# A change to a kernel

A Trainium2 kernel in raw Bass. Each change is traced through the code before it is run; then its result is given, and at the end why.

## The inputs

From the reference program:

~~~python
kernel_name = 'mk_hybrid_d1_jaxref_r4_0b1111'
~~~

The reference program's inputs, by name, type and shape:

~~~text
L0_attn_a_x: float32 [8, 512, 256]
L0_attn_a_Win: float32 [256, 512]
L0_attn_a_bin_: float32 [512]
L0_attn_a_Bp: float32 [512, 16]
L0_attn_a_Cp: float32 [16, 512]
L0_attn_a_Dp: float32 [512]
L0_attn_a_Wout: float32 [512, 256]
L0_attn_a_bout: float32 [256]
L0_attn_b_context: float32 [2, 512, 256]
L0_attn_b_Wqkvu: float32 [1024, 256]
L0_attn_b_bqkvu: float32 [1024]
L0_attn_b_Wout: float32 [256, 256]
L0_attn_b_bout: float32 [256]
L0_attn_b_theta: float32 [16, 1, 16]
L0_attn_b_ln_w: float32 [256]
L0_attn_b_ln_b: float32 [256]
L0_ffn_Wg: float32 [256, 8]
L0_ffn_bg: float32 [8]
L0_ffn_We: float32 [8, 256, 256]
L0_ffn_be: float32 [8, 256]
~~~

## The kernel

This version passes the check below. Parts that the changes do not touch are left out, as marked.

~~~python
from contextlib import ExitStack
import numpy as np
import concourse.bass as bass
from concourse import mybir
ALU = mybir.AluOpType
ACT = mybir.ActivationFunctionType
AX = mybir.AxisListType
F32 = mybir.dt.float32
F32R = mybir.dt.float32r
BF16 = mybir.dt.bfloat16
U32 = mybir.dt.uint32
I32 = mybir.dt.int32
P = 128
B, L, D = 8, 512, 256
T = L // P
KD = D // P
DI = 512
MI = DI // P
DS = 16
DH = 16
# ... lines 21 to 27 stand in the diff
LPAD = 16
DECAY = 0.9
EPS = 1e-5
SENTINEL = -3.0e38
TWO_PI_1, TWO_PI_2 = 6.28125, 0.0019350051879882812
TWO_PI_3 = float(2 * np.pi - TWO_PI_1 - TWO_PI_2)
# ... lines 34 to 36 left out
def columns(*widths):
    at, out = 0, {}
    for name, w in widths:
        out[name] = (at, at + w)
        at += w
    return out, at
CON, CON_W = columns(("ident", P), ("mask", P), ("pos", L), ("before", P), ("expert", NE), ("first", NE), ("lane", 1),
                     ("place", B * T), ("tile", TILES), ("sel2", 2))
PAR, PAR_W = columns(("bin", MI), ("dp", MI), ("bp", MI * DS), ("cp", MI * DS), ("bq", KD), ("bu", KD), ("theta", KD),
                     ("lnw", KD), ("lnb", KD), ("bg", NE), ("wg", KD * NE))
ROWS, ROWS_W = columns(("bkv", 2 * D), ("bout", D), ("bo", D))
def shape_constants():
    c = np.zeros((P, CON_W), np.float32)
    c[:, slice(*CON["ident"])] = np.eye(P)
    c[:, slice(*CON["mask"])] = np.kron(np.eye(P // DH), np.ones((DH, DH)))
    c[:, slice(*CON["pos"])] = np.arange(L)[None, :]
    c[0:2, slice(*CON["sel2"])] = [[0, 1], [1, -1]]
    c[:, slice(*CON["before"])] = np.triu(np.ones((P, P)), 1)
    c[:, slice(*CON["expert"])] = np.arange(NE)[None, :]
    c[:, slice(*CON["first"])] = np.arange(NE)[None, :] * ROOM * P
    c[:, slice(*CON["lane"])] = np.arange(P)[:, None]
    c[:, slice(*CON["place"])] = 2 * (np.arange(B * T)[None, :] * P + np.arange(P)[:, None]) + 1
    c[:, slice(*CON["tile"])] = np.arange(TILES)[None, :]
    return c
def build(nc, x, consts, params, win, wout, wqkvu, wo, we, be2, rows2, slots, chosen, out):
    with ExitStack() as ctx:
        def sb(name, shape, dt=F32):
            return ctx.enter_context(nc.sbuf_tensor(name, shape, dt))
        def sem(name):
            return ctx.enter_context(nc.semaphore(name))
        X = sb("X", [P, B * T, D])
        con, par = sb("con", [P, CON_W]), sb("par", [P, PAR_W])
        ident, head_mask, pos, expert, first_slot, lane, place, tile = (
            con[:, slice(*CON[n])] for n in ("ident", "mask", "pos", "expert", "first", "lane", "place", "tile"))
        sel2 = CON["sel2"][0]
        bin_s, dp_s, bq_s, bu_s, theta_s, lnw_s, lnb_s, bg_s, wg_s = (
            par[:, slice(*PAR[n])] for n in ("bin", "dp", "bq", "bu", "theta", "lnw", "lnb", "bg", "wg"))
        win_h, win_l = sb("win_h", [P, KD, DI], F32R), sb("win_l", [P, KD, DI], F32R)
        wq_h, wq_l = sb("wq_h", [P, KD, 4 * D], F32R), sb("wq_l", [P, KD, 4 * D], F32R)
        we_h, we_l = sb("we_h", [P, KD, NE * D], F32R), sb("we_l", [P, KD, NE * D], F32R)
        be_rows, rows = sb("be_rows", [2, NE * D], F32R), sb("rows", [2, ROWS_W], F32R)
        ones_f, ones2 = sb("ones_f", [2, P]), sb("ones2", [2, P], F32R)
        wout_s, wo_s = sb("wout_s", [P, MI, D]), sb("wo_s", [P, KD, D])
        bc_s, g_s = sb("bc_s", [P, MI * DS]), sb("g_s", [P, MI])
        decay, minus_half = sb("decay", [P, L]), sb("minus_half", [P, T])
        cosT, sinT = sb("cosT", [P, KD, L]), sb("sinT", [P, KD, L])
        cosN, sinN = sb("cosN", [P, T, D]), sb("sinN", [P, T, D])
        stats, mv = sb("stats", [P, T, 6]), sb("mv", [P, T, 2])
        veps, rstd = sb("veps", [P, T]), sb("rstd", [P, T])
        XN = sb("XN", [P, T, D])
        XH, XL = sb("XH", [P, KD, L], F32R), sb("XL", [P, KD, L], F32R)
        work = sb("work", [P, 12 * 1024])
        def part(k, n, w):
            return work[:, k * 1024:k * 1024 + n * w].rearrange("p (n w) -> p n w", n=n)
        XI, XG, SG = part(0, MI, L), part(2, MI, L), part(4, MI, L)
        Y = [part(6, MI, L), part(8, MI, L)]
        SQ, QC, QS = part(0, KD, L), part(1, KD, L), part(2, KD, L)
        KS, KC, KSN, V = part(3, T, D), part(4, T, D), part(5, T, D), part(6, T, D)
        KVM = part(7, 2 * KD, P)
# ... lines 96 to 104 stand in the diff
        be_raw = work[0:2, 10 * 1024:12 * 1024]
        wq_raw = [cosN[:].rearrange("p t d -> p (t d)"), sinN[:].rearrange("p t d -> p (t d)")]
        rows_raw = cosT[0:2, :, :].rearrange("p k l -> p (k l)")
        rstats, rmv = sb("rstats", [P, T, 6]), sb("rmv", [P, T, 2])
        rveps, rrstd = sb("rveps", [P, T]), sb("rrstd", [P, T])
        XNR = [sb(f"XNR{i}", [P, T, ROW]) for i in range(2)]
        XT = sb("XT", [P, KD, L])
        LGX, M8, MIX = sb("LGX", [P, T, LPAD]), sb("M8", [P, T, 8]), sb("MIX", [P, T, 8], U32)
        EI, GAP = sb("EI", [P, T, 2]), sb("GAP", [P, T])
        MASK, BOTH = sb("MASK", [P, T, 2, NE], BF16), sb("BOTH", [P, T, NE], BF16)
        POS, PICK, SLOT = sb("POS", [P, T, NE]), sb("PICK", [P, T, 2, NE]), sb("SLOT", [P, T, 2])
        IDX = [sb(f"IDX{i}", [P, 2 * T], U32) for i in range(2)]
        before, ones_b = sb("before", [P, P], BF16), sb("ones_b", [P, P], BF16)
        NEXT = sb("NEXT", [P, NE])
        PAD = sb("PAD", [P, ROW])
        PADI = sb("PADI", [P, NE], U32)
        CNT, NT, CI, ones_e = sb("CNT", [P, NE]), sb("NT", [P, NE]), sb("CI", [P, NE]), sb("ones_e", [P, NE])
# ... lines 122 to 133 stand in the diff
        ld_we = [sem("ld_we0"), sem("ld_we1")]
        fills_p, fills_v = sem("fills_p"), sem("fills_v")
        win_hi, win_lo, wq_hi, wq_lo, we_hi, we_lo = (
            sem(n) for n in ("win_hi", "win_lo", "wq_hi", "wq_lo", "we_hi", "we_lo"))
        rows_hi, rows_a, rows_done, bc_done, g_done = (sem(n) for n in ("rows_hi", "rows_a", "rows_done", "bc_done", "g_done"))
        before_done = sem("before_done")
        arg_step, arg_done, trig_done, trig_t, trig_n = (sem(n) for n in ("arg_step", "arg_done", "trig_done", "trig_t", "trig_n"))
        st_done, mv_done, rs_add, rs_done = sem("st_done"), sem("mv_done"), sem("rs_add"), sem("rs_done")
        xn_done, t_done, hi_done, lo_done = sem("xn_done"), sem("t_done"), sem("hi_done"), sem("lo_done")
        a_win, a_silu, a_xg, a_scan, a_y, a_out, a_x1 = (
            sem("a_" + n) for n in ("win", "silu", "xg", "scan", "y", "out", "x1"))
        r_st, r_mv, r_add, r_rs, r_xn, r_t, r_xt, r_logit, r_lg, r_m8, r_mi, r_ei, r_gap = (
            sem("r_" + n) for n in ("st", "mv", "add", "rs", "xn", "t", "xt", "logit", "lg", "m8", "mi", "ei", "gap"))
        r_mask, r_both, r_cols, r_row, r_rank, r_pos, r_next, r_pick, r_slot, r_idx = (
# ... lines 148 to 155 stand in the diff
        final1 = [sem(f"final{i}") for i in range(B)]
        b_kv, b_ks, b_v, b_kc, b_q, b_sq, b_qc, b_qs, b_u, b_ut, b_outer, b_kvm = (
            sem("b_" + n) for n in ("kv", "ks", "v", "kc", "q", "sq", "qc", "qs", "u", "ut", "outer", "kvm"))
        b_o, b_ost, b_omv, b_oadd, b_ors, b_on, b_ot, b_ona, b_z, b_out, b_x3 = (
            sem("b_" + n) for n in ("o", "ost", "omv", "oadd", "ors", "on", "ot", "ona", "z", "out", "x3"))
        stored = sem("stored")
        LN_A, LN_B = 0, 1
        def after_first(b):
            return not isinstance(b, int) or b > 0
        wait_value = [nc.vector.alloc_register("wait_value"), nc.gpsimd.alloc_register("wait_value")]
        def wait_apart(engine, semaphore, value):
            if not isinstance(value, int):
                engine.reg_mov(wait_value[engine is nc.gpsimd], value)
                value = wait_value[engine is nc.gpsimd]
            engine.wait_ge(fills_p if engine is nc.gpsimd else fills_v, 2)
            engine.wait_ge(semaphore, value)
        def mm3(pe, acc, pairs, more=False):
            n = len(pairs)
            for i, (ah, al, bh, bl) in enumerate(pairs):
                pe.matmul(acc, ah, bh, start=(i == 0), stop=False)
                pe.matmul(acc, ah, bl, start=False, stop=False)
                last = pe.matmul(acc, al, bh, start=False, stop=(i == n - 1 and not more))
            return last
        def row(name):
            return rows[:, slice(*ROWS[name])]
        def two_tiles(b, h):
            return X[:, bass.ds(b * T + 2 * h, 2), :]
# ... lines 183 to 186 left out
        def _(sp):
            xt = x.rearrange("b (t p) d -> p (b t) d", p=P)
            ot = out.rearrange("b (t p) d -> p (b t) d", p=P)
            sp.dma_start(X[:, 0:T, :], xt[:, 0:T, :]).then_inc(ld_x0, 16)
            sp.dma_start(con[:, :], consts).then_inc(ld_con, 16)
            sp.dma_start(par[:, :], params).then_inc(ld_par, 16)
            sp.dma_start(X[:, T:, :], xt[:, T:, :]).then_inc(ld_x, 16)
            sp.dma_start(wout_s[:], wout.rearrange("(m p) n -> p m n", p=P)).then_inc(ld_wout, 16)
            sp.dma_start(wo_s[:], wo.rearrange("(k p) n -> p k n", p=P)).then_inc(ld_wo, 16)
            for e in range(NE):
                if e >= 2:
                    sp.wait_ge(we_lo, e - 1)
                sp.dma_start(we_raw[e % 2], we.rearrange("(k p) n -> p k n", p=P)[:, :, e * D:(e + 1) * D]).then_inc(ld_we[e % 2], 16)
# ... lines 200 to 220 stand in the diff
                for parity in range(2):
                    sp.wait_ge(r_scattered[parity], 16 * 2 * T * (B // 2) * (f + 1))
                sp.wait_ge(padded, 16 * NE * (f + 1))
# ... lines 224 to 236 stand in the diff
            sp.wait_ge(stored, 16 * B)
        @block.tensor
        def _(pe):
            def transposes(b, p):
                q = p * B + b
                pe.wait_ge(xn_done, q + 1)
                if p or after_first(b):
                    pe.wait_ge(lo_done, q * KD)
                for c in range(KD):
                    for t in range(T):
                        last = pe.transpose(TB[c][:, t * P:(t + 1) * P], XN[:, t, c * P:(c + 1) * P], ident)
                    last.then_inc(t_done, 1)
            def win_products(b):
                pe.wait_ge(lo_done, b * KD + KD)
                for m in range(MI):
                    if after_first(b) or m >= 2:
                        pe.wait_ge(a_silu, b * MI + m - 1)
                    mm3(pe, GB[m % 2], [(win_h[:, k, m * P:(m + 1) * P], win_l[:, k, m * P:(m + 1) * P],
                                     XH[:, k, :], XL[:, k, :]) for k in range(KD)]).then_inc(a_win, 1)
            def wout_products(b, y, h):
                if h == 0:
                    pe.wait_ge(a_y, b * MI + MI)
                if after_first(b):
                    pe.wait_ge(a_x1, (b - 1) * 2 + h + 1)
                for t in (2 * h, 2 * h + 1):
                    acc = GB[4 + h][:, (t % 2) * D:(t % 2 + 1) * D]
                    for m in range(MI):
                        pe.matmul(acc, y[:, m, t * P:(t + 1) * P], wout_s[:, m, :], start=(m == 0), stop=False)
                    last = pe.matmul(acc, ones2[:, :], row("bout"), start=False, stop=True)
                last.then_inc(a_out, 1)
            def route_transposes(b, f, parity):
                r = f * B + b
                pe.wait_ge(r_xn, r + 1)
                if f or after_first(b):
                    pe.wait_ge(r_next, r)
                    pe.wait_ge(r_logit, r)
                for c in range(KD):
                    for t in range(T):
                        last = pe.transpose(GB[2 + c][:, t * P:(t + 1) * P], XNR[parity][:, t, c * P:(c + 1) * P], ident)
# ... lines 276 to 284 left out
            def route_ranks(b, f):
# ... lines 286 to 288 left out
                pe.matmul(GB[3][:, 0:T * NE], before[:, :], both, start=True, stop=False)
                for u in range(1, T):
                    pe.matmul(GB[3][:, u * NE:T * NE], ones_b[:, :], both[:, 0:(T - u) * NE], start=False, stop=(u == T - 1))
                for u in range(T):
                    last = pe.matmul(GB[3][:, T * NE:(T + 1) * NE], ones_b[:, :], both[:, u * NE:(u + 1) * NE],
# ... lines 294 to 318 left out
            with pe.Fori(0, (B - 4) // 2) as i:
                a_body(i * 2 + 1, 1, True, True, True)
                a_body(i * 2 + 2, 0, True, True, True)
            a_body(B - 3, 1, True, True, True)
            a_body(B - 2, 0, True, False, True)
            a_body(B - 1, 1, False, False, True)
# ... lines 325 to 370 stand in the diff
            pe.wait_ge(we_lo, B)
            pe.wait_ge(rows_done, 2)
            experts(0)
            pe.wait_ge(trig_done, 2 * KD)
            pe.wait_ge(e_lo, TILES // 2)
            for i, tab in enumerate((cosT, sinT)):
                if i:
                    pe.wait_ge(trig_n, 2)
                for t in range(T):
                    for c in range(KD):
                        last = pe.transpose(TB[t // 2][:, (t % 2) * D + c * P:(t % 2) * D + (c + 1) * P],
                                            tab[:, c, t * P:(t + 1) * P], ident)
# ... lines 383 to 385 left out
            def kv_products(b, tiles):
                for t in tiles:
# ... lines 388 to 390 left out
                    elif after_first(b):
                        pe.wait_ge(b_ut, (b - 1) * KD + t + 1)
                    mm3(pe, GB[t % 2], [(XH[:, k, t * P:(t + 1) * P], XL[:, k, t * P:(t + 1) * P],
                                         wq_h[:, k, D:3 * D], wq_l[:, k, D:3 * D]) for k in range(KD)], more=True)
                    pe.matmul(GB[t % 2], ones2[:, :], row("bkv"), start=False, stop=True).then_inc(b_kv, 1)
            def feature_products(b, first_col, done):
                for m in range(KD):
# ... lines 398 to 402 left out
                    mm3(pe, GB[m], [(wq_h[:, k, col:col + P], wq_l[:, k, col:col + P], XH[:, k, :], XL[:, k, :])
# ... lines 404 to 406 left out
            def u_products(b):
                feature_products(b, 3 * D, b_u)
# ... lines 409 to 420 left out
            def attend(b):
# ... lines 422 to 424 left out
                for h in range(2):
                    for t in (2 * h, 2 * h + 1):
                        for c in range(KD):
                            at = (t % 2) * D + c * P
# ... lines 429 to 470 left out
            pe.wait_ge(e_y, TILES)
# ... lines 472 to 494 left out
        def _(act):
            def high_part(b, p, free, count):
# ... lines 497 to 499 left out
                for c in range(KD):
                    act.wait_ge(t_done, q * KD + c + 1)
                    act.activation(XH[:, c, :], TB[c], ACT.Copy).then_inc(hi_done, 1)
# ... lines 503 to 506 left out
            def route_copies(b, f):
                for c in range(KD):
                    act.wait_ge(r_t, (f * B + b) * KD + c + 1)
                    act.activation(XT[:, c, :], GB[2 + c], ACT.Copy).then_inc(r_xt, 1)
            def route_columns(b, f, parity):
                act.wait_ge(r_gap, f * B + b + 1)
                act.activation(XNR[parity][:, :, R_DW], GAP[:, :], ACT.Tanh, scale=0.5)
                act.activation(XNR[parity][:, :, R_TO], place[:, bass.ds(b * T, T)], ACT.Copy).then_inc(r_cols, 1)
            def silu(b, m):
# ... lines 516 to 518 left out
                act.activation(XI[:, m, :], GB[m % 2], ACT.Silu, bias=bin_s[:, m:m + 1]).then_inc(a_silu, 1)
            def scaled(b, m):
                act.wait_ge(a_silu, b * MI + m + 1)
                act.mul(XG[:, m, :], XI[:, m, :], g_s[:, m:m + 1]).then_inc(a_xg, 1)
# ... lines 523 to 528 left out
            def we_high(e, ring, count):
                act.wait_ge(ld_we[ring], count * 16)
                act.activation(we_h[:, :, bass.ds(e * D, D)], we_raw[ring], ACT.Copy).then_inc(we_hi, 1)
# ... lines 532 to 542 left out
            act.activation(win_h[:], win_raw, ACT.Copy).then_inc(win_hi, 1)
# ... lines 544 to 548 left out
            act.activation(rows[:, :], rows_raw, ACT.Copy).then_inc(rows_hi, 1)
            act.wait_ge(fills_p, 2)
            act.activation(ones2[:, :], ones_f[:, :], ACT.Copy).then_inc(rows_hi, 1)
            act.wait_ge(ld_con, 16)
            act.activation(before[:, :], con[:, slice(*CON["before"])], ACT.Copy).then_inc(before_done, 1)
            high_part(1, LN_A, a_win, MI)
            for k in range(KD):
                act.wait_ge(ld_wq[k], 16)
                act.activation(wq_h[:, k, :], wq_raw[k], ACT.Copy).then_inc(wq_hi, 1)
            a_body(0, 0, True, True, False, 1)
            with act.Fori(0, (B - 4) // 2) as i:
# ... lines 560 to 563 left out
            a_body(B - 1, 1, False, False, True, B // 2)
            route_copies(B - 1, 0)
            route_columns(B - 1, 0, 1)
            act.wait_ge(ld_be, 16)
            act.activation(be_rows[:, :], be_raw, ACT.Copy).then_inc(rows_hi, 1)
            act.wait_ge(arg_done, 1)
# ... lines 570 to 602 stand in the diff
                for h in range(2):
                    act.wait_ge(trig_t, 2 * i + h + 1)
                    act.activation(tab[:, 2 * h:2 * h + 2, :], bank2(TB[h]), ACT.Copy).then_inc(trig_n, 1)
            def kv_parts(b, tiles):
                for t in tiles:
                    act.wait_ge(b_kv, b * T + t + 1)
                    if after_first(b):
                        act.wait_ge(b_kc, b * 4)
                        act.wait_ge(b_outer, b)
                    act.activation(KS[:, t, :], GB[t % 2][:, 0:D], ACT.Silu).then_inc(b_ks, 1)
                    act.activation(V[:, t, :], GB[t % 2][:, D:2 * D], ACT.Copy).then_inc(b_v, 1)
            def q_part(b):
                for m in range(KD):
                    act.wait_ge(b_q, b * KD + m + 1)
                    if after_first(b):
                        act.wait_ge(b_qc, b * KD)
                        act.wait_ge(b_qs, b * KD)
                    act.activation(SQ[:, m, :], GB[m], ACT.Silu, bias=bq_s[:, m:m + 1]).then_inc(b_sq, 1)
            def u_part(b):
                for m in range(KD):
                    act.wait_ge(b_u, b * KD + m + 1)
                    if after_first(b):
                        act.wait_ge(b_z, b * KD)
                    act.activation(UT[:, m, :], GB[m], ACT.Identity, bias=bu_s[:, m:m + 1]).then_inc(b_ut, 1)
            def affine(b):
                for c in range(KD):
                    act.wait_ge(b_ot, b * KD + c + 1)
                    if after_first(b):
                        act.wait_ge(b_z, b * KD)
                    act.activation(ONA[:, c, :], TB[c], ACT.Identity, scale=lnw_s[:, c:c + 1],
# ... lines 633 to 662 left out
        def _(pool):
# ... lines 664 to 675 left out
            def scatter(b, f, parity):
# ... lines 677 to 681 left out
                for t in range(T):
                    for k in range(2):
                        j = 2 * t + k
                        pool.indirect_dma_start(out=slots, out_offset=bass.IndirectOffsetOnAxis(ap=IDX[parity][:, j:j + 1], axis=0),
                                                in_=XNR[parity][:, t, :], in_offset=None).then_inc(r_scattered[parity], 16)
            def we_low(e, ring):
                pool.wait_ge(we_hi, e + 1)
                cols = bass.ds(e * D, D)
                pool.tensor_tensor(we_l[:, :, cols], we_raw[ring], we_h[:, :, cols].bitcast(F32), ALU.subtract).then_inc(we_lo, 1)
            def pad_slots(f):
                pool.wait_ge(pad_idx, f + 1)
                for e in range(NE):
                    pool.indirect_dma_start(out=slots, out_offset=bass.IndirectOffsetOnAxis(ap=PADI[:, e:e + 1], axis=0),
                                            in_=PAD[:, :], in_offset=None).then_inc(padded, 16)
# ... lines 696 to 714 left out
            pool.memset(PAD[:, R_E1:R_E1 + 1], -1.0).then_inc(fills_p, 1)
            pool.memset(PAD[:, R_TO:R_TO + 1], NOWHERE).then_inc(fills_p, 1)
            pool.wait_ge(fills_p, 7)
            pool.dma_start(slots[NE * ROOM * P:, :].rearrange("(n p) w -> p n w", p=P),
                           PAD[:, :].unsqueeze(1).to_broadcast([P, NE, ROW])).then_inc(spare, 16)
# ... lines 720 to 723 left out
            a_body(1, 1, True, False, True)
            a_body(2, 0, True, True, True)
            with pool.Fori(1, (B - 4) // 2) as i:
                a_body(i * 2 + 1, 1, True, True, True)
                a_body(i * 2 + 2, 0, True, True, True)
            a_body(B - 3, 1, True, True, False)
# ... lines 730 to 749 stand in the diff
                pool.dma_start(X[:, bass.ds(b * T, T), :], by_choice[1][:, bass.ds(b * T, T), :], accum_op=ALU.add).then_inc(added1[b % 2], 16)
            def add_second(b):
                pool.wait_ge(added1[b % 2], (b // 2 + 1) * 16)
                if b >= 2:
                    pool.wait_ge(added2[b % 2], (b // 2) * 16)
                pool.dma_start(X[:, bass.ds(b * T, T), :], by_choice[0][:, bass.ds(b * T, T), :], accum_op=ALU.add).then_inc(added2[b % 2], 16)
            def q_parts(b):
                for c in range(KD):
                    pool.wait_ge(b_sq, b * KD + c + 1)
                    if after_first(b):
# ... lines 760 to 805 left out
        def _(dve):
# ... lines 807 to 826 left out
            def low_part(b, p):
                q = p * B + b
                for c in range(KD):
                    dve.wait_ge(hi_done, q * KD + c + 1)
                    dve.tensor_tensor(XL[:, c, :], TB[c], XH[:, c, :].bitcast(F32), ALU.subtract).then_inc(lo_done, 1)
# ... lines 832 to 848 left out
            def a_residual(b):
                for h in range(2):
                    dve.wait_ge(a_out, b * 2 + h + 1)
                    dve.tensor_tensor(two_tiles(b, h), bank2(GB[4 + h]), two_tiles(b, h), ALU.add).then_inc(a_x1, 1)
# ... lines 853 to 862 left out
            def route_normalise(b, f, parity):
# ... lines 864 to 867 left out
                for t in range(T):
                    last = dve.tensor_scalar(XNR[parity][:, t, 0:D], X[:, bass.ds(b * T + t, 1), :].squeeze(1), rmv[:, t, 0:1],
                                             rrstd[:, t:t + 1], ALU.subtract, ALU.mult)
                last.then_inc(r_xn, 1)
            def route_choice(b, f):
                r = f * B + b
                dve.wait_ge(r_logit, r + 1)
                dve.tensor_tensor(LGX[:, :, 0:NE], GB[2][:, 0:T * NE].rearrange("p (t e) -> p t e", t=T),
# ... lines 876 to 884 left out
                if f or after_first(b):
                    dve.wait_ge(r_cols, r)
                dve.tensor_tensor(GAP[:, :], M8[:, :, 0], M8[:, :, 1], ALU.subtract).then_inc(r_gap, 1)
# ... lines 888 to 890 left out
                dve.tensor_tensor(MASK[:], expert.unsqueeze(1).unsqueeze(1).to_broadcast([P, T, 2, NE]),
                                  EI[:].unsqueeze(3).to_broadcast([P, T, 2, NE]), ALU.is_equal).then_inc(r_mask, 1)
                dve.wait_ge(r_mask, r + 1)
                dve.tensor_tensor(BOTH[:], MASK[:, :, 0, :], MASK[:, :, 1, :], ALU.add).then_inc(r_both, 1)
            def route_slots(b, f, parity):
                r = f * B + b
                dve.wait_ge(r_rank, r + 1)
                if after_first(b):
                    dve.wait_ge(r_next, r)
                elif f:
                    dve.wait_ge(tab_done, 1)
                dve.tensor_tensor(POS[:], GB[3][:, 0:T * NE].rearrange("p (t e) -> p t e", t=T),
                                  NEXT[:, :].unsqueeze(1).to_broadcast([P, T, NE]), ALU.add).then_inc(r_pos, 1)
                dve.wait_ge(r_pos, r + 1)
                dve.tensor_tensor(NEXT[:, :], NEXT[:, :], GB[3][:, T * NE:(T + 1) * NE], ALU.add).then_inc(r_next, 1)
                dve.tensor_tensor(PICK[:], MASK[:], POS[:].unsqueeze(2).to_broadcast([P, T, 2, NE]), ALU.mult).then_inc(r_pick, 1)
                dve.wait_ge(r_pick, r + 1)
                dve.tensor_reduce(SLOT[:], PICK[:], AX.X, ALU.add).then_inc(r_slot, 1)
                dve.wait_ge(r_cols, r + 1)
                dve.tensor_scalar(XNR[parity][:, :, R_W2], XNR[parity][:, :, R_DW], -0.5, 0.5, ALU.mult, ALU.add)
# ... lines 911 to 918 stand in the diff
                    dve.wait_ge(tab_step, steps[0])
                dve.wait_ge(r_next, (f + 1) * B)
                dve.tensor_scalar(PADI[:, :], NEXT[:, :], lane, None, ALU.add).then_inc(pad_idx, 1)
                step(dve.tensor_tensor(CNT[:, :], NEXT[:, :], first_slot, ALU.subtract))
                step(dve.tensor_scalar(CNT[:, :], CNT[:, :], float(P - 1), 1.0 / P, ALU.add, ALU.mult))
                step(dve.tensor_scalar(CNT[:, :], CNT[:, :], 0.5 / P - 0.5, ROUND, ALU.add, ALU.add))
                step(dve.tensor_scalar(NT[:, :], CNT[:, :], -ROUND, None, ALU.add))
                step(dve.tensor_tensor_scan(CI[:, :], ones_e[:, :], NT[:, :], 0.0, ALU.mult, ALU.add))
                step(dve.tensor_tensor(CMP, tile.unsqueeze(2).to_broadcast([P, TILES, NE]),
                                       CI[:, :].unsqueeze(1).to_broadcast([P, TILES, NE]), ALU.is_ge))
                step(dve.tensor_reduce(ET[:, :], CMP, AX.X, ALU.add))
                step(dve.tensor_tensor(CMP, CMP, NT[:, :].unsqueeze(1).to_broadcast([P, TILES, NE]), ALU.mult))
                step(dve.tensor_reduce(SKIP[:, :], CMP, AX.X, ALU.add))
                step(dve.tensor_tensor(RT[:, :], tile, SKIP[:, :], ALU.subtract))
                step(dve.scalar_tensor_tensor(out=RT[:, :], in0=ET[:, :], scalar=float(ROOM), in1=RT[:, :],
                                              op0=ALU.mult, op1=ALU.add))
                step(dve.tensor_scalar(EC[:, :], ET[:, :], float(NE - 1), None, ALU.min))
# ... lines 936 to 948 stand in the diff
            def a_body(b, parity, has1, has2, has3, routes):
                if routes:
                    route_moments(b - 1, 0)
                if has2:
                    normalise(b + 2, LN_A)
                if has1:
                    channels(b + 1, Y[1 - parity], (lambda: route_normalise(b - 1, 0, 1 - parity)) if routes else None)
                elif routes:
# ... lines 957 to 978 left out
            dve.tensor_tensor(bc_s[:, :], par[:, slice(*PAR["bp"])], par[:, slice(*PAR["cp"])], ALU.mult).then_inc(bc_done, 1)
            normalise(0, LN_A)
            dve.wait_ge(win_hi, 1)
            dve.tensor_tensor(win_l[:], win_raw, win_h[:].bitcast(F32), ALU.subtract).then_inc(win_lo, 1)
# ... lines 983 to 999 left out
            for k in range(KD):
                dve.wait_ge(wq_hi, k + 1)
                dve.tensor_tensor(wq_l[:, k, :], wq_raw[k], wq_h[:, k, :].bitcast(F32), ALU.subtract).then_inc(wq_lo, 1)
# ... lines 1003 to 1005 left out
            with dve.Fori(0, (B - 4) // 2) as i:
# ... lines 1007 to 1012 left out
            split_rows(1, be_rows, be_raw)
            def trig_arguments():
                steps = [0]
                def step(ins):
                    steps[0] += 1
                    ins.then_inc(arg_step, 1)
                def settle():
                    dve.wait_ge(arg_step, steps[0])
                for c in range(KD):
                    step(dve.tensor_scalar(th[:, c, :], pos, theta_s[:, c:c + 1], None, ALU.mult))
                settle()
                step(dve.tensor_scalar(whole[:, 0:KD, :], th, INV_TWO_PI, ROUND, ALU.mult, ALU.add))
                step(dve.tensor_scalar(turn[:, KD:, :], th, INV_TWO_PI, 0.25, ALU.mult, ALU.add))
                settle()
                step(dve.tensor_scalar(whole[:, KD:, :], turn[:, KD:, :], ROUND, None, ALU.add))
                settle()
                step(dve.tensor_scalar(whole, whole, -ROUND, None, ALU.add))
                settle()
                for s in range(2):
                    mine = slice(s * KD, (s + 1) * KD)
                    for i, of_2pi in enumerate((TWO_PI_1, TWO_PI_2, TWO_PI_3)):
                        step(dve.scalar_tensor_tensor(out=turn[:, mine, :], in0=whole[:, mine, :], scalar=-of_2pi,
                                                      in1=th if i == 0 else turn[:, mine, :], op0=ALU.mult, op1=ALU.add))
                        settle()
                step(dve.tensor_scalar(turn[:, KD:, :], turn[:, KD:, :], float(np.pi / 2), None, ALU.add))
# ... lines 1038 to 1075 stand in the diff
                if after_first(b):
                    dve.wait_ge(b_outer, b)
                for part_, tab in ((KC, cosN), (KSN, sinN)):
                    dve.tensor_tensor(part_[:, 2 * h:2 * h + 2, :], KS[:, 2 * h:2 * h + 2, :], tab[:, 2 * h:2 * h + 2, :],
                                      ALU.mult).then_inc(b_kc, 1)
            def q_parts(b):
                for c in range(KD):
                    dve.wait_ge(b_sq, b * KD + c + 1)
                    if after_first(b):
                        dve.wait_ge(b_o, b * 2)
                    dve.tensor_tensor(QC[:, c, :], SQ[:, c, :], cosT[:, c, :], ALU.mult).then_inc(b_qc, 1)
            def masked_sums(b):
                dve.wait_ge(b_outer, b + 1)
                if after_first(b):
                    dve.wait_ge(b_o, b * 2)
                dve.tensor_tensor(KVM, GB[5].rearrange("p (g n) -> p g n", g=2 * KD),
                                  head_mask.unsqueeze(1).to_broadcast([P, 2 * KD, P]), ALU.mult).then_inc(b_kvm, 1)
            def out_moments(b):
                for t in range(T):
                    if t % 2 == 0:
                        dve.wait_ge(b_o, b * 2 + t // 2 + 1)
                    last = dve.bn_stats(ostats[:, t, :], GB[4 + t // 2][:, (t % 2) * D:(t % 2 + 1) * D])
# ... lines 1098 to 1102 left out
            def out_normalise(b):
                dve.wait_ge(b_ors, b + 1)
                if after_first(b):
                    dve.wait_ge(b_ot, b * KD)
                for t in range(T):
                    last = dve.tensor_scalar(ON[:, t, :], GB[4 + t // 2][:, (t % 2) * D:(t % 2 + 1) * D], omv[:, t, 0:1],
                                             orstd[:, t:t + 1], ALU.subtract, ALU.mult)
                last.then_inc(b_on, 1)
            def gated(b):
                for c in range(KD):
                    dve.wait_ge(b_ona, b * KD + c + 1)
                    dve.wait_ge(b_ut, b * KD + c + 1)
                    if c == 0 and after_first(b):
                        dve.wait_ge(b_out, b * 2)
                    dve.tensor_tensor(ZT[:, c, :], UT[:, c, :], ONA[:, c, :], ALU.mult).then_inc(b_z, 1)
            def b_residual(b):
                for h in range(2):
                    dve.wait_ge(b_out, b * 2 + h + 1)
                    dve.tensor_tensor(two_tiles(b, h), bank2(GB[4 + h]), two_tiles(b, h), ALU.add).then_inc(b_x3, 1)
# ... lines 1122 to 1167 left out
def kernel(**inputs):
# ... lines 1169 to 1201 left out
    chosen = nc.dram_tensor("chosen", (2 * B * L, D), F32, kind="Internal").ap()
# ... lines 1203 to 1205 left out
~~~

## The check

Each version is built for the chip and then run in the instruction-level simulator with its race detector on. The run must end, and the outputs must be finite and agree with the reference within bounds. A version can fail by a data race, a semaphore race, a deadlock, NaN or inf, wrong values, a read of memory that it has not written, or a refusal by the build. The simulator fills memory that was never written with NaN and refuses most reads of bytes that still belong to an earlier tile.

## Change 1, to the kernel above

~~~diff
--- before.py
+++ after.py
@@ -21,7 +21,9 @@
 NE = 8
 ROOM = B * L // P + 1
 TILES = 2 * B * T + NE
-QUADS = TILES // 4
+AT_ONCE = 8
+PAIRS = AT_ONCE // 2
+ROUNDS = TILES // AT_ONCE
 ROW = 260
 R_W2, R_DW, R_E1, R_TO = D, D + 1, D + 2, D + 3
 NOWHERE = 1.0e6
@@ -96,9 +98,9 @@
         ON, ONA, UT, ZT = part(8, T, D), part(9, KD, L), part(10, KD, L), part(11, KD, L)
         ostats, omv = sb("ostats", [P, T, 6]), sb("omv", [P, T, 2])
         oveps, orstd = sb("oveps", [P, T]), sb("orstd", [P, T])
-        XR = work[:, 0:4 * ROW].rearrange("p (s w) -> p s w", s=4)
-        YO = part(2, 4, D)
-        EXH, EXL = [XH[:, i, :] for i in range(2)], [XL[:, i, :] for i in range(2)]
+        XR = work[:, 0:AT_ONCE * ROW].rearrange("p (s w) -> p s w", s=AT_ONCE)
+        YO = part(3, AT_ONCE, D)
+        EXH, EXL = ([whole_[:, i, :] for whole_ in parts for i in range(KD)] for parts in ((XH, win_h), (XL, win_l)))
         th, whole, turn = part(5, KD, L), part(6, 2 * KD, L), part(8, 2 * KD, L)
         we_raw = [part(10, KD, D), work[:, 10752:11264].rearrange("p (k d) -> p k d", k=KD)]
         win_raw = part(11, KD, DI)
@@ -122,12 +124,13 @@
         CMP = work[:, 4096:4096 + TILES * NE].rearrange("p (t e) -> p t e", e=NE)
         ET, SKIP, RT = sb("ET", [P, TILES]), sb("SKIP", [P, TILES]), sb("RT", [P, TILES])
         EC = sb("EC", [P, TILES])
-        RP_f, EP_f = sb("RP_f", [1, TILES // 2]), sb("EP_f", [1, QUADS])
-        RP, EP = sb("RP", [1, TILES // 2], I32), sb("EP", [1, QUADS], I32)
-        IND, GW, DEST = sb("IND", [P, 4]), sb("GW", [P, 4]), sb("DEST", [P, 4], U32)
+        RP_f, EP_f = sb("RP_f", [1, TILES // 2]), sb("EP_f", [1, ROUNDS])
+        RP, EP = sb("RP", [1, TILES // 2], I32), sb("EP", [1, ROUNDS], I32)
+        IND, GW, DEST = sb("IND", [P, AT_ONCE]), sb("GW", [P, AT_ONCE]), sb("DEST", [P, AT_ONCE], U32)
         ps = ctx.enter_context(nc.psum_tensor("ps", [P, 8, 512], F32))
         TB = [ps[:, 0, :], ps[:, 1, :]]
         GB = [ps[:, 2 + i, :] for i in range(6)]
+        ET4 = [TB[0], TB[1], GB[4], GB[5]]
         ld_con, ld_par, ld_x0, ld_x, ld_win, ld_wout = (sem("ld_" + n) for n in ("con", "par", "x0", "x", "win", "wout"))
         ld_wq = [sem("ld_wq0"), sem("ld_wq1")]
         ld_wo, ld_be, ld_rows = (sem("ld_" + n) for n in ("wo", "be", "rows"))
@@ -148,8 +151,8 @@
             sem("r_" + n) for n in ("mask", "both", "cols", "row", "rank", "pos", "next", "pick", "slot", "idx"))
         r_scattered = [sem("r_scattered0"), sem("r_scattered1")]
         tab_step, tab_done, pad_idx, padded, spare = (sem(n) for n in ("tab_step", "tab_done", "pad_idx", "padded", "spare"))
-        e_row = [sem(f"e_row{i}") for i in range(4)]
-        e_sent = [sem(f"e_sent{i}") for i in range(4)]
+        e_row = [sem(f"e_row{i}") for i in range(AT_ONCE)]
+        e_sent = [sem(f"e_sent{i}") for i in range(AT_ONCE)]
         e_t, e_hi, e_lo, e_mm, e_ind, e_gate1, e_gate, e_y = (
             sem("e_" + n) for n in ("t", "hi", "lo", "mm", "ind", "gate1", "gate", "y"))
         added1, added2 = ([sem(f"added{k}_{i}") for i in range(2)] for k in (1, 2))
@@ -200,21 +203,21 @@
             sp.wait_ge(we_lo, NE)
             sp.dma_start(be_raw, be2).then_inc(ld_be, 16)
             pairs_read = sp.alloc_register("pairs_read")
-            def quad_rows(i, f):
-                q = f * QUADS + i
-                for u in range(2):
-                    two = sp.value_load(RP[0:1, bass.ds(i * 2 + u, 1)], min_val=0, max_val=(1 << 18) - 1)
-                    before_this = f or after_first(i)
-                    if before_this:
-                        sp.reg_mov(pairs_read, q * 2 + u - 1)
+            def round_rows(i, f):
+                g = f * ROUNDS + i
+                for j in range(PAIRS):
+                    two = sp.value_load(RP[0:1, bass.ds(i * PAIRS + j, 1)], min_val=0, max_val=(1 << 18) - 1)
+                    used = f or after_first(i)
+                    if used:
+                        sp.reg_mov(pairs_read, (g - 1) * PAIRS + j + 1)
                     for v in range(2):
-                        s = 2 * u + v
                         first = sp.snap(nc.s_assert_within(((two >> 9) if v else two) & 511, 0, NE * ROOM + NE - 1,
                                                            skip_runtime_bounds_check_because="the table has no other tiles") * P)
-                        if before_this:
+                        if used:
                             sp.wait_ge(tab_done, f + 1)
                             sp.wait_ge(e_t, pairs_read)
                             sp.wait_ge(e_gate, pairs_read)
+                        s = 2 * j + v
                         sp.dma_start(XR[:, s, :], slots[bass.ds(first, P), :]).then_inc(e_row[s], 16)
             for f in range(2):
                 sp.wait_ge(tab_done, f + 1)
@@ -224,13 +227,13 @@
                 if f == 0:
                     sp.wait_ge(spare, 16)
                     sp.wait_ge(a_y, B * MI)
-                    quad_rows(0, 0)
-                    with sp.Fori(1, QUADS) as i:
-                        quad_rows(i, 0)
+                    round_rows(0, 0)
+                    with sp.Fori(1, ROUNDS) as i:
+                        round_rows(i, 0)
                 else:
                     sp.wait_ge(b_z, B * KD)
-                    with sp.Fori(0, QUADS) as i:
-                        quad_rows(i, 1)
+                    with sp.Fori(0, ROUNDS) as i:
+                        round_rows(i, 1)
             for b in range(B):
                 sp.wait_ge(final1[b], 32)
                 sp.dma_start(ot[:, b * T:(b + 1) * T, :], X[:, b * T:(b + 1) * T, :]).then_inc(stored, 16)
@@ -325,46 +328,49 @@
             route_transposes(B - 1, 0, 1)
             route_logits(B - 1, 0)
             route_ranks(B - 1, 0)
-            def slot_transposes(q, parity):
+            def slot_transposes(g, j):
                 for v in range(2):
-                    pe.wait_ge(e_row[2 * parity + v], (q >> 1) * 16 + 16)
-                if not isinstance(q, int) or q >= 2:
-                    pe.wait_ge(e_lo, q - 1)
+                    pe.wait_ge(e_row[2 * j + v], g * 16 + 16)
+                if after_first(g):
+                    pe.wait_ge(e_lo, (g - 1) * PAIRS + j + 1)
                 for v in range(2):
                     for c in range(KD):
                         at = (v * KD + c) * P
-                        last = pe.transpose(TB[parity][:, at:at + P], XR[:, 2 * parity + v, c * P:(c + 1) * P], ident)
+                        last = pe.transpose(ET4[j][:, at:at + P], XR[:, 2 * j + v, c * P:(c + 1) * P], ident)
                 last.then_inc(e_t, 1)
-            def slot_products(q, parity, choices):
-                pe.wait_ge(e_lo, q + 1)
+            def slot_products(g, j, choices):
+                pe.wait_ge(e_lo, g * PAIRS + j + 1)
+                if after_first(g):
+                    pe.wait_ge(e_y, (g - 1) * AT_ONCE + 2 * j + 2)
                 for v in range(2):
-                    s = 2 * parity + v
-                    if not isinstance(q, int) or q >= 2:
-                        pe.wait_ge(e_y, q * 2 + v - 3)
-                    first = pe.snap(((choices >> (3 * s)) & 7) * D, min_val=0, max_val=(NE - 1) * D)
+                    out_ = GB[j][:, v * D:(v + 1) * D]
+                    first = pe.snap(((choices >> (3 * (2 * j + v))) & 7) * D, min_val=0, max_val=(NE - 1) * D)
                     for k in range(KD):
                         at = (v * KD + k) * P
-                        high, low = EXH[parity][:, at:at + P], EXL[parity][:, at:at + P]
-                        pe.matmul(GB[s][:, 0:D], high, we_h[:, k, bass.ds(first, D)], start=(k == 0), stop=False)
-                        pe.matmul(GB[s][:, 0:D], high, we_l[:, k, bass.ds(first, D)], start=False, stop=False)
-                        pe.matmul(GB[s][:, 0:D], low, we_h[:, k, bass.ds(first, D)], start=False, stop=False)
-                    pe.matmul(GB[s][:, 0:D], ones2[:, :], be_rows[:, bass.ds(first, D)], start=False, stop=True).then_inc(e_mm, 1)
-            def quad(i, f, more):
-                q = (f * QUADS + i) * 2
-                choices = pe.value_load(EP[0:1, bass.ds(i, 1)], min_val=0, max_val=4095)
-                slot_transposes(q + 1, 1)
-                slot_products(q, 0, choices)
-                if more:
-                    slot_transposes(q + 2, 0)
-                slot_products(q + 1, 1, choices)
+                        high, low = EXH[j][:, at:at + P], EXL[j][:, at:at + P]
+                        pe.matmul(out_, high, we_h[:, k, bass.ds(first, D)], start=(k == 0), stop=False)
+                        pe.matmul(out_, high, we_l[:, k, bass.ds(first, D)], start=False, stop=False)
+                        pe.matmul(out_, low, we_h[:, k, bass.ds(first, D)], start=False, stop=False)
+                    last = pe.matmul(out_, ones2[:, :], be_rows[:, bass.ds(first, D)], start=False, stop=True)
+                last.then_inc(e_mm, 1)
+            def round_(i, f, more):
+                g = f * ROUNDS + i
+                choices = pe.value_load(EP[0:1, bass.ds(i, 1)], min_val=0, max_val=(1 << 3 * AT_ONCE) - 1)
+                for j in range(PAIRS):
+                    if j + 2 < PAIRS:
+                        slot_transposes(g, j + 2)
+                    elif more:
+                        slot_transposes(g + 1, j + 2 - PAIRS)
+                    slot_products(g, j, choices)
             def experts(f):
                 pe.wait_ge(tab_done, f + 1)
                 pe.wait_ge(r_next, (f + 1) * B)
-                slot_transposes(f * QUADS * 2, 0)
-                quad(0, f, True)
-                with pe.Fori(1, QUADS - 1) as i:
-                    quad(i, f, True)
-                quad(QUADS - 1, f, False)
+                slot_transposes(f * ROUNDS, 0)
+                slot_transposes(f * ROUNDS, 1)
+                round_(0, f, True)
+                with pe.Fori(1, ROUNDS - 1) as i:
+                    round_(i, f, True)
+                round_(ROUNDS - 1, f, False)
             pe.wait_ge(a_silu, B * MI)
             pe.wait_ge(lo_done, B * KD)
             pe.wait_ge(a_x1, B * 2)
@@ -570,33 +576,34 @@
             for s, tab in enumerate((sinT, cosT)):
                 for c in range(KD):
                     act.activation(tab[:, c, :], turn[:, s * KD + c, :], ACT.Sin).then_inc(trig_done, 1)
-            def slot_high(q, parity):
-                act.wait_ge(e_t, q + 1)
-                if not isinstance(q, int) or q >= 2:
-                    act.wait_ge(e_mm, q * 2 - 2)
-                act.activation(EXH[parity], TB[parity], ACT.Copy).then_inc(e_hi, 1)
-            def slot_outputs(q, parity):
+            def slot_high(g, j):
+                act.wait_ge(e_t, g * PAIRS + j + 1)
+                if after_first(g):
+                    act.wait_ge(e_mm, (g - 1) * PAIRS + j + 1)
+                act.activation(EXH[j], ET4[j], ACT.Copy).then_inc(e_hi, 1)
+            def slot_outputs(g, j):
+                act.wait_ge(e_mm, g * PAIRS + j + 1)
+                act.wait_ge(e_gate, g * PAIRS + j + 1)
                 for v in range(2):
-                    s, n = 2 * parity + v, q * 2 + v
-                    act.wait_ge(e_mm, n + 1)
-                    if v == 0:
-                        act.wait_ge(e_gate, q + 1)
-                    if not isinstance(q, int) or q >= 2:
-                        act.wait_ge(e_sent[s], (q >> 1) * 16)
-                    act.mul(YO[:, s, :], GB[s][:, 0:D], GW[:, s:s + 1]).then_inc(e_y, 1)
-            def quad(i, f, more):
-                q = (f * QUADS + i) * 2
-                slot_high(q + 1, 1)
-                slot_outputs(q, 0)
-                if more:
-                    slot_high(q + 2, 0)
-                slot_outputs(q + 1, 1)
+                    s = 2 * j + v
+                    if after_first(g):
+                        act.wait_ge(e_sent[s], g * 16)
+                    act.mul(YO[:, s, :], GB[j][:, v * D:(v + 1) * D], GW[:, s:s + 1]).then_inc(e_y, 1)
+            def round_(i, f, more):
+                g = f * ROUNDS + i
+                for j in range(PAIRS):
+                    if j + 2 < PAIRS:
+                        slot_high(g, j + 2)
+                    elif more:
+                        slot_high(g + 1, j + 2 - PAIRS)
+                    slot_outputs(g, j)
             def experts(f):
-                slot_high(f * QUADS * 2, 0)
-                quad(0, f, True)
-                with act.Fori(1, QUADS - 1) as i:
-                    quad(i, f, True)
-                quad(QUADS - 1, f, False)
+                slot_high(f * ROUNDS, 0)
+                slot_high(f * ROUNDS, 1)
+                round_(0, f, True)
+                with act.Fori(1, ROUNDS - 1) as i:
+                    round_(i, f, True)
+                round_(ROUNDS - 1, f, False)
             experts(0)
             act.wait_ge(wq_lo, 2)
             for i, tab in enumerate((cosN, sinN)):
@@ -730,20 +737,17 @@
             a_body(B - 2, 0, True, True, False)
             a_body(B - 1, 1, True, True, False)
             finish_routing(0)
-            def send(q, parity):
-                for v in range(2):
-                    s = 2 * parity + v
-                    wait_apart(pool, e_y, q * 2 + v + 1)
-                    pool.indirect_dma_start(out=chosen, out_offset=bass.IndirectOffsetOnAxis(ap=DEST[:, s:s + 1], axis=0),
-                                            in_=YO[:, s, :], in_offset=None, bounds_check=2 * B * L - 1,
-                                            oob_is_err=False).then_inc(e_sent[s], 16)
+            def send(g, s):
+                wait_apart(pool, e_y, g * AT_ONCE + s + 1)
+                pool.indirect_dma_start(out=chosen, out_offset=bass.IndirectOffsetOnAxis(ap=DEST[:, s:s + 1], axis=0),
+                                        in_=YO[:, s, :], in_offset=None, bounds_check=2 * B * L - 1,
+                                        oob_is_err=False).then_inc(e_sent[s], 16)
             def experts(f):
-                with pool.Fori(0, QUADS) as i:
-                    q = (i + f * QUADS) * 2
-                    send(q, 0)
-                    send(q + 1, 1)
-                for s in range(4):
-                    pool.wait_ge(e_sent[s], 16 * QUADS * (f + 1))
+                with pool.Fori(0, ROUNDS) as i:
+                    for s in range(AT_ONCE):
+                        send(i + f * ROUNDS, s)
+                for s in range(AT_ONCE):
+                    pool.wait_ge(e_sent[s], 16 * ROUNDS * (f + 1))
             experts(0)
             by_choice = chosen.rearrange("(t p k) d -> k p t d", p=P, k=2)
             def add_first(b):
@@ -911,8 +915,9 @@
                 dve.tensor_copy(XNR[parity][:, :, R_E1], EI[:, :, 0])
                 dve.wait_ge(r_slot, r + 1)
                 dve.tensor_copy(IDX[parity][:, :], SLOT[:].rearrange("p t k -> p (t k)")).then_inc(r_idx, 1)
+            TABLE_STEPS = 12 + AT_ONCE
             def tile_table(f):
-                steps = [f * 16]
+                steps = [f * TABLE_STEPS]
                 def step(ins):
                     steps[0] += 1
                     ins.then_inc(tab_step, 1)
@@ -936,13 +941,13 @@
                 two = RT[0:1, :].rearrange("p (n v) -> p n v", v=2)
                 step(dve.scalar_tensor_tensor(out=RP_f[:, :], in0=two[:, :, 1], scalar=512.0, in1=two[:, :, 0],
                                               op0=ALU.mult, op1=ALU.add))
-                four = EC[0:1, :].rearrange("p (n v) -> p n v", v=4)
-                step(dve.scalar_tensor_tensor(out=EP_f[:, :], in0=four[:, :, 3], scalar=8.0, in1=four[:, :, 2],
+                each = EC[0:1, :].rearrange("p (n v) -> p n v", v=AT_ONCE)
+                step(dve.scalar_tensor_tensor(out=EP_f[:, :], in0=each[:, :, AT_ONCE - 1], scalar=8.0, in1=each[:, :, AT_ONCE - 2],
                                               op0=ALU.mult, op1=ALU.add))
-                for v in (1, 0):
-                    step(dve.scalar_tensor_tensor(out=EP_f[:, :], in0=EP_f[:, :], scalar=8.0, in1=four[:, :, v],
+                for v in range(AT_ONCE - 3, -1, -1):
+                    step(dve.scalar_tensor_tensor(out=EP_f[:, :], in0=EP_f[:, :], scalar=8.0, in1=each[:, :, v],
                                                   op0=ALU.mult, op1=ALU.add))
-                assert steps[0] == (f + 1) * 16
+                assert steps[0] == (f + 1) * TABLE_STEPS
                 dve.tensor_copy(NEXT[:, :], first_slot)
                 dve.tensor_copy(RP[:, :], RP_f[:, :])
                 dve.tensor_copy(EP[:, :], EP_f[:, :]).then_inc(tab_done, 1)
@@ -1038,38 +1043,41 @@
                 settle()
                 dve.tensor_scalar(turn, turn, PI_BELOW, -PI_BELOW, ALU.min, ALU.max).then_inc(arg_done, 1)
             trig_arguments()
-            def slot_gates(q, i, parity):
-                two = slice(2 * parity, 2 * parity + 2)
+            def slot_gates(g, i, j):
+                two = slice(2 * j, 2 * j + 2)
+                q = g * PAIRS + j
                 for v in range(2):
-                    dve.wait_ge(e_row[2 * parity + v], (q >> 1) * 16 + 16)
-                if not isinstance(q, int) or q >= 2:
-                    dve.wait_ge(e_y, q * 2 - 2)
+                    dve.wait_ge(e_row[2 * j + v], g * 16 + 16)
+                if after_first(g):
+                    dve.wait_ge(e_y, (g - 1) * AT_ONCE + 2 * j + 2)
                     for v in range(2):
-                        dve.wait_ge(e_sent[2 * parity + v], (q >> 1) * 16)
-                dve.tensor_tensor(IND[:, two], XR[:, two, R_E1], EC[:, bass.ds(i * 4 + 2 * parity, 2)], ALU.is_equal).then_inc(e_ind, 1)
+                        dve.wait_ge(e_sent[2 * j + v], g * 16)
+                dve.tensor_tensor(IND[:, two], XR[:, two, R_E1], EC[:, bass.ds(i * AT_ONCE + 2 * j, 2)], ALU.is_equal).then_inc(e_ind, 1)
                 dve.wait_ge(e_ind, q + 1)
                 dve.tensor_tensor(DEST[:, two], XR[:, two, R_TO], IND[:, two], ALU.subtract)
                 dve.tensor_tensor(GW[:, two], XR[:, two, R_DW], IND[:, two], ALU.mult).then_inc(e_gate1, 1)
                 dve.wait_ge(e_gate1, q + 1)
                 dve.tensor_tensor(GW[:, two], GW[:, two], XR[:, two, R_W2], ALU.add).then_inc(e_gate, 1)
-            def slot_low(q, parity):
-                dve.wait_ge(e_hi, q + 1)
-                dve.tensor_tensor(EXL[parity], TB[parity], EXH[parity].bitcast(F32), ALU.subtract).then_inc(e_lo, 1)
-            def quad(i, f, more):
-                q = (f * QUADS + i) * 2
-                slot_low(q + 1, 1)
-                slot_gates(q + 1, i, 1)
-                if more:
-                    slot_low(q + 2, 0)
-                    slot_gates(q + 2, i + 1, 0)
+            def slot_low(g, j):
+                dve.wait_ge(e_hi, g * PAIRS + j + 1)
+                dve.tensor_tensor(EXL[j], ET4[j], EXH[j].bitcast(F32), ALU.subtract).then_inc(e_lo, 1)
+            def slots_ahead(g, i, j):
+                slot_low(g, j)
+                slot_gates(g, i, j)
+            def round_(i, f, more):
+                g = f * ROUNDS + i
+                for j in range(PAIRS):
+                    if j + 2 < PAIRS:
+                        slots_ahead(g, i, j + 2)
+                    elif more:
+                        slots_ahead(g + 1, i + 1, j + 2 - PAIRS)
             def experts(f):
-                q = f * QUADS * 2
-                slot_low(q, 0)
-                slot_gates(q, 0, 0)
-                quad(0, f, True)
-                with dve.Fori(1, QUADS - 1) as i:
-                    quad(i, f, True)
-                quad(QUADS - 1, f, False)
+                slots_ahead(f * ROUNDS, 0, 0)
+                slots_ahead(f * ROUNDS, 0, 1)
+                round_(0, f, True)
+                with dve.Fori(1, ROUNDS - 1) as i:
+                    round_(i, f, True)
+                round_(ROUNDS - 1, f, False)
             experts(0)
             def k_parts(b, h):
                 dve.wait_ge(b_ks, b * T + 2 * h + 2)
~~~

### Trace

1. The diff in order.
- Constants: QUADS=18 becomes AT_ONCE=8, PAIRS=4, ROUNDS=72//8=9.
- Views: XR is work columns 0..2080, YO is 3072..5120, and EXH/EXL gain the win_h/win_l halves.
- RP_f/RP stay [1,36]; EP_f/EP become [1,9]; IND/GW/DEST become 8 wide; ET4 is banks 0, 1, 6, 7.
- e_row and e_sent grow to 8 each.
- SP `round_rows`: 8 row loads a round.
- PE: transposes go to ET4[j], both tiles of a pair go to halves of GB[j], and e_mm counts once per pair.
- ACT, DVE: the same pair numbering, g*4+j; Pool: the sends count by tile, g*8+s.
- Table: eight 3-bit experts are packed, with 20 steps.

2. Table. The steps before EP are CNT three times, NT, CI, CMP, ET, CMP, SKIP, RT twice, EC, RP: 13. EP adds 1, and `range(5, -1, -1)` adds 6. The total is 20 = 12+8, so the assert holds. The largest word is 8^8-1 = 16777215, just under 2^24, so fp32 holds it exactly. Slot v lands at bits 3v, which matches `choices >> (3 * (2 * j + v))`. The `value_load` limit (1<<24)-1 agrees.

3. Do the new `work` ranges hit live data? XR now reaches 2080, into XG (2048..4096) in phase A and QS (2048..3072) in phase B. SP waits `a_y, B * MI` for f=0 and `b_z, B * KD` for f=1. The b_z chain passes through b_ona, b_ot, b_on, b_ors and b_o, so the PE reads of QS are over. The XG readers are in left-out lines, but a_y is the product's last stage.

4. YO slots 4..7 sit at 4096..5120, on top of CMP (4096..4672). ACT writes YO only after e_mm, whose PE stream begins with `pe.wait_ge(tab_done, f + 1)`. The last CMP read feeds SKIP, well before tab_done. For tile_table(1), the sends of f=0 were all awaited by Pool before add_first/add_second, and phase B's data descends from those sums. th starts at 5120, so YO ends exactly there, with no overlap with trig data.

5. KS (3072..4096) and KC (4096..5120) are new neighbours of YO. KS(0) is written after b_kv, which needs the batch-0 split of the updated X, hence the adds issued after `pool.wait_ge(e_sent[s], 16 * ROUNDS * (f + 1))`. The wait in phase B's normalise is left out; its value dependency is clear. In f=1, YO writes follow row loads gated on the last b_z, which comes after b_outer.

6. EXH[2..3] = win_h halves of [P,512] F32R, the same shape as XH halves. Are weights still read? The last win products precede, on PE, the transposes that raise e_t, and MATMULs complete in program order as the Trainium skill's tensor engine page states. ACT writes win_h after e_t, and DVE writes win_l after e_hi. The printed phase B products use wq only.

7. PSUM banks 6 and 7. Before experts(0), PE has `pe.wait_ge(a_x1, B * 2)`, so DVE has finished reading GB[4] and GB[5]. Before experts(1), tab_done=2 follows routing of X after the b_residual reads. Afterwards `e_lo, TILES // 2` = 36 equals 9*4 pairs, and `e_y, TILES` = 72 equals 9*8. Both unchanged waits still fit the new counts.

8. Two groups in one bank: v=0 ends with its bias matmul before v=1 issues start=True. The Trainium skill's PSUM page says start clears bits over the bank and leaves data. No v=0 accumulation follows, so its 256 columns survive. ACT reads only after the pair's single e_mm on v=1's last matmul, and PE reuses GB[j] after e_y >= (g-1)*8+2j+2. No engine meets another in the bank.

9. e_mm now totals 36 per pass where it was 72. Printed users are slot_high, (g-1)*4+j+1, and slot_outputs, g*4+j+1. A hidden wait for e_mm at TILES would hang; `high_part(b, p, free, count)` takes a semaphore from left-out calls. Nothing printed shows such a count.

10. Waits by number. First trip g=0: e_row[s] >= 16, no reuse waits. Middle g=4, j=1: SP waits e_t and e_gate >= 14, which is pair (3,1); PE transposes wait e_lo >= 14; DVE gates wait e_y >= 28 and e_sent[2], e_sent[3] >= 64; ACT waits e_mm >= 14. Last g=8, j=3: e_row[7] >= 144, products wait e_lo >= 36 and e_y >= 64, and the final sends raise each e_sent to 144. At g=9 the reuse waits ask 144 again and e_lo >= 33, already met. Each e_row and e_sent has one DMA in flight.

11. Deadlock? PE order is T(g,2), P(g,0), T(g,3), P(g,1), T(g+1,0), P(g,2), T(g+1,1), P(g,3). ACT and DVE use the same lookahead of two. DVE gates(g+1,0) needs e_y and the send of (g,0). ACT out(g,0) comes earlier, before high(g,3), and its gate was produced in the previous round. SP rows (g+1,0) need e_gate(g,0), earlier still. ACT high(g+1,0) needs P(g,0). Every edge points backwards.

12. Gates: `bass.ds(i * AT_ONCE + 2 * j, 2)` with i+1=8, j=1 ends at column 68 of 72, and the last round's j=3 ends at 72. GW reuse waits e_y; DEST reuse waits e_sent. ACT orders YO after e_gate, so Pool's DEST read follows through e_y.

13. Resources. SBUF growth is 48 bytes or less. Printed semaphores number roughly 150, below the 256 on the core, of which some are reserved. PE bodies hold 8 snaps and SP bodies 4 loads with 8 snaps, twice before; register capacity is not stated by the Trainium skill, and lifetimes inside one pair are short. This stays a small risk of refusal.

14. No fault follows from the printed lines. The riskiest new access is YO over CMP, KS and KC, closed by tab_done before the products and by Pool's e_sent waits before the adds. Remaining doubt lies in a hidden e_mm count and register pressure. The version is expected to pass.

Verdict before the run: it passes the check (chance of passing: 82 in 100).

### Result

The version passed the check.

## Why change 1 passed

A near version failed with a data race:

~~~text
PsumBankConflict: PSUM bank conflict (core 0): Activation READ(ps) and the earlier PE WRITE(ps) both use PSUM bank 2, partitions 0-31, and nothing orders them: the earlier instruction is PE instruction #633 and engine Activation is only synchronized with PE instructions through #627.
Prior Instruction I-1291 :  PE Matmult out=[dt.float32@ps_set+1280:[[4096, 128], [1, 256]]] in=[dt.float32r@we_h_set:R[PE_tmp_1285][[4096, 128], [1, 256]], dt.float32r@XL_set+384:[[1024, 128], [1, 128]]] start_tensor_calc=False stop_tensor_calc=False tile_size=(128, 128) tile_position=(0, 0) 
[cut]
~~~

From that version to this one:

~~~diff
--- before.py
+++ after.py
@@ -352,5 +352,6 @@
                         pe.matmul(out_, high, we_l[:, k, bass.ds(first, D)], start=False, stop=False)
                         pe.matmul(out_, low, we_h[:, k, bass.ds(first, D)], start=False, stop=False)
-                    pe.matmul(out_, ones2[:, :], be_rows[:, bass.ds(first, D)], start=False, stop=True).then_inc(e_mm, 1)
+                    last = pe.matmul(out_, ones2[:, :], be_rows[:, bass.ds(first, D)], start=False, stop=True)
+                last.then_inc(e_mm, 1)
             def round_(i, f, more):
                 g = f * ROUNDS + i
@@ -579,12 +580,11 @@
                 act.wait_ge(e_t, g * PAIRS + j + 1)
                 if after_first(g):
-                    act.wait_ge(e_mm, (g - 1) * AT_ONCE + 2 * j + 2)
+                    act.wait_ge(e_mm, (g - 1) * PAIRS + j + 1)
                 act.activation(EXH[j], ET4[j], ACT.Copy).then_inc(e_hi, 1)
             def slot_outputs(g, j):
+                act.wait_ge(e_mm, g * PAIRS + j + 1)
+                act.wait_ge(e_gate, g * PAIRS + j + 1)
                 for v in range(2):
                     s = 2 * j + v
-                    act.wait_ge(e_mm, g * AT_ONCE + s + 1)
-                    if v == 0:
-                        act.wait_ge(e_gate, g * PAIRS + j + 1)
                     if after_first(g):
                         act.wait_ge(e_sent[s], g * 16)
~~~

Both tiles of a pair now share one PSUM bank, through `out_ = GB[j][:, v * D:(v + 1) * D]`. The easiest break was ACT reading tile v=0 while PE still wrote tile v=1. `last.then_inc(e_mm, 1)` stands after the `v` loop, and `act.wait_ge(e_mm, g * PAIRS + j + 1)` stands before both `act.mul`, so no read starts until the pair's fourteenth and last matmul into that bank (7 matmuls a tile, 14 in all) is complete.

The near version raised `e_mm` at each tile's bias matmul and let ACT wait for `g * AT_ONCE + s + 1`. The message names bank 2, which is `GB[0]`. Its PE write starts at 1280 = 2*512 + 256, the v=1 half, with `XL` at 384, so v=1, k=1. The ACT read is not printed; it is likely the v=0 `act.mul` on columns 0 to 255. The columns are disjoint, but the bank and partitions are shared.

The deciding rule comes from the message and the Trainium skill's PSUM page: two engines must be ordered by bank and quadrant, not by address. For bank reuse, PE waits for `e_y` at `(g - 1) * AT_ONCE + 2 * j + 2`, after both reads.

On a chip. No chip run of this version is shown, and a pass in the simulator leaves that open.

The trace in hindsight. The forecast was right. Step 8 decided it: one bank for two tiles, one `e_mm` on the last v=1 matmul, and no ACT read before it. Recounts agree for step 2 (20 table steps, largest word 16777215), step 10 (14, 28, 64, 144, 36, 33) and step 12 (columns 68 and 72). One number is false: step 13 says "Printed semaphores number roughly 150"; the printed ones come to 137, below the 256 on the core, of which some are reserved. Steps 3, 5 and 9 leaned on left-out lines, and step 13 on an unstated register capacity. The pass settles, for the build and simulator only, the doubts about a hidden `e_mm` count and about register pressure.

To carry over. When a change puts the outputs of two tiles into one PSUM bank, check that the reader's first wait covers the last matmul into the whole bank, not only the matmul that finishes its own columns, and that the wait counts follow the new increment rate.
